# A change to a kernel

A Trainium2 kernel in raw Bass. Each change is traced through the code before it is run; then its result is given, and at the end why.

## The inputs

The reference program's inputs, by name, type and shape:

~~~text
L0_attn_hidden_states: float32 [8, 256, 256]
L0_attn_Wq: float32 [2048, 256]
L0_attn_Wk: float32 [512, 256]
L0_attn_Wv: float32 [512, 256]
L0_attn_Wo: float32 [256, 2048]
L0_attn_bo: float32 [256]
L0_ffn_Wg: float32 [8, 256, 256]
L0_ffn_Wu: float32 [8, 256, 256]
L0_ffn_Wd: float32 [8, 256, 256]
L0_ffn_Ga: float32 [2, 256, 64]
L0_ffn_Gb: float32 [2, 64, 256]
L0_ffn_Ua: float32 [2, 256, 64]
L0_ffn_Ub: float32 [2, 64, 256]
L0_ffn_Da: float32 [2, 256, 64]
L0_ffn_Db: float32 [2, 64, 256]
L0_ffn_Wr: float32 [256, 8]
L0_ffn_temperature: float32 [1]
L1_attn_Wq: float32 [256, 192]
L1_attn_Wk: float32 [256, 192]
L1_attn_Wv: float32 [256, 384]
L1_attn_Wa: float32 [256, 6]
L1_attn_Wb: float32 [256, 6]
L1_attn_Wg: float32 [256, 384]
L1_attn_Wo: float32 [384, 256]
L1_attn_conv_wq: float32 [192, 4]
L1_attn_conv_wk: float32 [192, 4]
L1_attn_conv_wv: float32 [384, 4]
L1_attn_A_log: float32 [6]
L1_attn_dt_bias: float32 [6]
L1_attn_norm_weight: float32 [64]
L1_ffn_gate_W: float32 [6, 256]
L1_ffn_W1: float32 [6, 256, 176]
L1_ffn_b1: float32 [6, 176]
L1_ffn_W2: float32 [6, 176, 256]
L1_ffn_b2: float32 [6, 256]
~~~

## The kernel

This version passes the check below. Parts that the changes do not touch are left out, as marked.

~~~python
import math
from contextlib import ExitStack
import concourse.bass as bass
from concourse import mybir
from concourse.alu_op_type import AluOpType as ALU
ACT = mybir.ActivationFunctionType
F32 = mybir.dt.float32
BF16 = mybir.dt.bfloat16
F32R = mybir.dt.float32r
I32 = mybir.dt.int32
AX_X = mybir.AxisListType.X
P = 128
BATCH, SEQ, HID = 8, 256, 256
TOKENS = BATCH * SEQ
TILES = TOKENS // P
DC = HID // P
# ... lines 17 to 27 left out
        self.ident = sb("ident", [P, P])
# ... lines 29 to 66 left out
class Ahead:
# ... lines 68 to 77 left out
        self.high, self.low = [[sb(x, [P, DC, GROUP], F32R)] for x in ("high", "low")]
# ... lines 79 to 94 left out
    def root(self, act, S):
# ... lines 96 to 100 left out
        nc.scalar.activation(self.r0[:], self.lnv[:], ACT.Exp, scale=-0.5).then_inc(S["ln_root_ready"], 1)
# ... lines 102 to 120 left out
    def take_high(self, act, S, bank, c, slot):
        act.wait_ge(S["ln_turned"], c + 1)
        self.nc.scalar.copy(self.high[slot][:, c, :], bank).then_inc(S["ln_high_ready"], 1)
        self.nc.scalar.copy(self.xnT[slot][:, c, :], bank).then_inc(S["ln_high_ready"], 1)
# ... lines 125 to 133 left out
def attention(nc, r, ahead, next_weights, hidden, w_q, w_k, w_v, w_o, b_o):
    with ExitStack() as ctx:
# ... lines 136 to 139 left out
        ps = ctx.enter_context(nc.psum_tensor("a_ps", [P, 8, 512], F32))
# ... lines 141 to 176 left out
        with nc.sbuf_tensor("a_raw", [P, len(BLOCKS_AT), DC, WCOLS], F32) as raw, nc.Block() as block:
# ... lines 178 to 203 left out
            def _(act):
                ahead.root(act, L)
                for j in range(2):
                    act.wait_ge(w_loaded[j], 16)
                    nc.scalar.copy(w_high[:, :, BLOCKS_AT[j]:BLOCKS_AT[j] + WCOLS], raw[:, j]).then_inc(w_rounded, 1)
                for c in range(DC):
                    ahead.take_high(act, L, ps[:, OTB[c], :], c, 0)
                for j in range(2, len(BLOCKS_AT)):
                    act.wait_ge(w_loaded[j], 16)
                    nc.scalar.copy(w_high[:, :, BLOCKS_AT[j]:BLOCKS_AT[j] + WCOLS], raw[:, j]).then_inc(w_rounded, 1)
# ... lines 214 to 227 left out
        def round_(i, following, split_weights=False):
            with nc.Block() as block:
# ... lines 230 to 235 left out
                def _(dve):
                    done = [0]
                    def link(ins):
                        done[0] += 1
                        ins.then_inc(dve_done, 1)
# ... lines 241 to 313 left out
                def _(act):
                    def take(job, dst):
                        act.wait_ge(proj_ready, job + 1)
                        nc.scalar.copy(dst, ps[:, PROJ[job % 2], :]).then_inc(proj_taken, 1)
# ... lines 318 to 334 left out
                    def copy_oT(h):
# ... lines 336 to 338 left out
                        nc.scalar.copy(oT[:, 0, h % HALF, :], ps[:, OTB[h % 2], :]).then_inc(oT_copied, 1)
                    def weight_highs(k):
                        heads = slice(k * SPLIT_HEADS, (k + 1) * SPLIT_HEADS)
                        act.wait_ge(wo_loaded, 16)
                        nc.scalar.copy(wo_high[:, heads, :], wo[:, heads, :]).then_inc(wo_rounded, 1)
# ... lines 344 to 356 left out
                def _(pe):
# ... lines 358 to 360 left out
                    high, low = ahead.high[0], ahead.low[0]
# ... lines 362 to 460 left out
NE, FE, RANK, NLORA = 8, 256, 64, 2
# ... lines 462 to 474 left out
def experts(nc, r, ahead, gate_up_weights, Wd, Ga, Gb, Ua, Ub, Da, Db, Wr, temperature):
    with ExitStack() as ctx:
# ... lines 477 to 480 left out
        ps = ctx.enter_context(nc.psum_tensor("b_ps", [P, 8, 512], F32))
# ... lines 482 to 485 left out
        low = sb("low", [P, 2, NE, DC, FE], F32R)
# ... lines 487 to 509 left out
        class Router:
# ... lines 511 to 519 left out
            def sigmoid(self, act):
                act.wait_ge(R["z_ready"], 1)
                nc.scalar.activation(ez[:], z[:], ACT.Exp, scale=-1.0).then_inc(R["ez_ready"], 1)
            def weightings(self, act):
                act.wait_ge(R["dist_ready"], 1)
                nc.scalar.activation(zw[:], dist[:], ACT.Exp, scale=-1.0 / 0.1).then_inc(R["exps_ready"], 1)
                nc.scalar.activation(fb[:], dist[:], ACT.Exp, scale=-1.0 / 0.3).then_inc(R["exps_ready"], 1)
            def link(self, dve, ins):
                self.done += 1
                ins.then_inc(R["route_chain"], 1)
# ... lines 530 to 587 left out
        with before_rounds, nc.Block() as block:
# ... lines 589 to 660 left out
            def _(act):
                def highs(k, e):
# ... lines 663 to 665 left out
                    nc.scalar.copy(dst[:, EXPERT_ORDER[e]], src[:, EXPERT_ORDER[e]]).then_inc(split_done, 1)
# ... lines 667 to 684 left out
        def round_(i, slot, following):
            router = Router(1 - slot)
            with nc.Block() as block:
# ... lines 688 to 744 left out
                def _(act):
# ... lines 746 to 751 left out
                    def mid_highs(e):
                        if e >= 2:
                            act.wait_ge(down_ready, 2 * (e - 1))
                        for m in range(FC):
                            act.wait_ge(product_ready, FC * e + m + 1)
                            nc.scalar.copy(mid[:, 0, e % 2, m, :], product[:, m, :]).then_inc(mid_high_ready, 1)
# ... lines 758 to 838 left out
DH, DK, DV = 6, 32, 64
KEYS, VALS = DH * DK, DH * DV
TAPS = 4
SUB = 16
BLOCKS = P // SUB
HALVES = SEQ // P
UNITS = DH * HALVES
# ... lines 846 to 848 left out
JOBS = tuple((j * P, P) for j in range((2 * KEYS + VALS) // P))
QK_JOBS = 2 * KEYS // P
ATANH_TERMS = 8
class NormAll:
# ... lines 853 to 901 left out
    def root(self, act, part, first, end):
# ... lines 903 to 906 left out
        nc.scalar.activation(self.r0[:, first:end], self.lnv[:, first:end], ACT.Exp, scale=-0.5
# ... lines 908 to 910 left out
    def turn(self, pe, ps, ident, g):
        if g >= 2:
            pe.wait_ge(self.copied, DC * (g - 1))
        for t in range(g * GROUP_TILES, (g + 1) * GROUP_TILES):
            nth = t - self.start
            pe.wait_ge(self.xn_ready, nth + 1)
            for c in range(DC):
                at = (t % GROUP_TILES) * P
                mm = self.nc.tensor.transpose(ps[:, self.bank(g, c), at:at + P],
                                              self.xn[:, nth % self.RING, c * P:(c + 1) * P], ident[:])
            mm.then_inc(self.turned, 1)
    def copy(self, act, ps, g):
        act.wait_ge(self.turned, GROUP_TILES * (g + 1) - self.start)
        for c in range(DC):
            self.nc.scalar.copy(self.xnT[:, c, g * GROUP:(g + 1) * GROUP], ps[:, self.bank(g, c), :]
                                ).then_inc(self.copied, 1)
    def copy_first(self, act, first_xnT):
        for c in range(DC):
            self.nc.scalar.copy(self.xnT[:, c, 0:GROUP], first_xnT[:, c, :]).then_inc(self.copied, 1)
# ... lines 930 to 935 left out
PER_BATCH = {
    "tap_ready": len(JOBS), "job_ready": len(JOBS), "conv_step": (TAPS - 1) * len(JOBS), "silu_done": len(JOBS),
    "square_ready": QK_JOBS, "a_spread": 16 * (1 + DH),
# ... lines 939 to 945 stand in the diff
    "root_ready": 2, "gated": 1, "o_done": 1, "oT_ready": 2, "oT_copied": 2, "out_ready": 2, "out_added": 1,
}
def at(name, b, v):
    return b * PER_BATCH[name] + v
def delta(nc, r, n, w_q, w_k, w_v, w_a, w_b, w_g, w_o, conv_q, conv_k, conv_v, a_log, dt_bias, norm_weight):
    with ExitStack() as ctx:
# ... lines 952 to 955 left out
        ps = ctx.enter_context(nc.psum_tensor("c_ps", [P, 8, 512], F32))
# ... lines 957 to 967 left out
        off_blocks = sb("off_blocks", [P, 1, P])
# ... lines 969 to 973 left out
        beta = sb("beta", [P, TILES, DH])
# ... lines 975 to 977 left out
        chan = sb("chan", [P, len(JOBS), SEQ])
        square = sb("square", [P, QK_JOBS, SEQ])
# ... lines 980 to 983 left out
        S = {x: sem(x) for x in PER_BATCH}
        def load_weights(sp):
            def row(a, m):
                return a.rearrange("(a n) -> a n", a=1).to_broadcast([P, m])
# ... lines 988 to 991 left out
            loads = [(win[:, :, 0:P], w_q[:, 0:P].rearrange("(c p) n -> p c n", p=P)),
# ... lines 993 to 998 left out
                     (taps[:, QK_JOBS:, :], conv_v.rearrange("(j p) n -> p j n", p=P)),
# ... lines 1000 to 1028 left out
        decays(nc, r, n, ps, S, win, wo, normw, taps, chan, square, a_all, g_all, xnT, wab, dtb, neg_rate, beta, a_dram,
               g_dram, gates_loaded, loaded, masks, load_weights, make_masks,
               (blocks, even_neg, odd_neg, off_blocks, head_ones, own, urep, inv))
        batches(nc, r, n, ps, S, win, wgate, wo, taps, qk_scale, eps, blocks, even_neg, odd_neg, off_blocks, head_ones, own,
                urep, inv, xnT, beta, a_dram, g_dram, state, chan, square, kq, a_all, g_all)
def spread_decays(nc, sp, a_dram, g_dram, a_all, g_all, batch, signal):
    sp.dma_start(a_all[:].rearrange("p h t -> p (h t)"), a_dram[batch].to_broadcast([P, DH * SEQ])
                 ).then_inc(signal, 16)
    for h in range(DH):
        rows = slice((h % 4) * DK, (h % 4 + 1) * DK)
        cols = slice(h * P, (h + 1) * P)
        sp.dma_start(g_all[rows, h // 4, :], g_dram[batch, cols].to_broadcast([DK, P])).then_inc(signal, 16)
SPREADS = 16 * (1 + DH)
class Channels:
    def __init__(self, nc, S, ps, banks, win, taps, chan, square, xnT):
        self.nc, self.S, self.ps, self.banks = nc, S, ps, banks
        self.win, self.taps, self.chan, self.square, self.xnT = win, taps, chan, square, xnT
# ... lines 1046 to 1051 left out
        nc, S = self.nc, self.S
# ... lines 1053 to 1059 left out
    def tap(self, act, b, j):
        m = JOBS[j][1]
        act.wait_ge(self.S["job_ready"], at("job_ready", b, self.through(j)))
        self.nc.scalar.activation(self.chan[0:m, j, :], self.place(j), ACT.Copy,
                                  scale=self.taps[0:m, j, TAPS - 1:TAPS]).then_inc(self.S["tap_ready"], 1)
# ... lines 1065 to 1074 left out
    def silu(self, act, b, j):
        m = JOBS[j][1]
        act.wait_ge(self.S["conv_step"], at("conv_step", b, (TAPS - 1) * (j + 1)))
        self.nc.scalar.activation(self.chan[0:m, j, :], self.chan[0:m, j, :], ACT.Silu
                                  ).then_inc(self.S["silu_done"], 1)
    def squares(self, pool, b, j):
        m = JOBS[j][1]
        pool.wait_ge(self.S["silu_done"], at("silu_done", b, j + 1))
        self.nc.gpsimd.tensor_tensor(self.square[0:m, j, :], self.chan[0:m, j, :], self.chan[0:m, j, :], ALU.mult
                                     ).then_inc(self.S["square_ready"], 1)
LOADS, GATE_LOADS = 14, 4
CONVS = len(JOBS) * (TAPS - 1)
def decays(nc, r, n, ps, S, win, wo, normw, taps, chan, square, a_all, g_all, xnT, wab, dtb, neg_rate, beta_all, a_dram,
           g_dram, gates_loaded, loaded, masks, load_weights, make_masks, consts):
    blocks, even_neg, odd_neg, off_blocks, head_ones, own, urep, inv = consts
    with ExitStack() as ctx:
# ... lines 1091 to 1107 left out
        with nc.Block() as block:
# ... lines 1109 to 1119 left out
            def _(act):
# ... lines 1121 to 1130 left out
                nc.scalar.activation(u[:], u[:], ACT.Exp, scale=-1.0).then_inc(exps_ready, 1)
                nc.scalar.activation(beta_all[:], ab[:, :, DH:], ACT.Exp, scale=-1.0).then_inc(exps_ready, 1)
# ... lines 1133 to 1171 left out
            def _(dve):
                done = [0]
                def link(ins):
                    done[0] += 1
                    ins.then_inc(chained, 1)
# ... lines 1177 to 1214 left out
                nc.vector.tensor_tensor(poly[:], poly[:], neg_rate[:].to_broadcast(TH), ALU.mult).then_inc(a_in, 1)
# ... lines 1216 to 1218 left out
                for g in range(GROUPS):
                    ins = nc.vector.tensor_copy(
# ... lines 1221 to 1223 left out
                for b in range(BATCH):
                    nc.vector.tensor_tensor_scan(gT[:, b, :], aT[:, HALVES * b + 1, :], zeros_row[:], 1.0,
# ... lines 1226 to 1232 left out
def batches(nc, r, n, ps, S, win, wgate, wo, taps, qk_scale, eps, blocks, even_neg, odd_neg, off_blocks, head_ones, own,
            urep, inv, xnT, beta, a_dram, g_dram, state, chan, square, kq, a_all, g_all):
    with ExitStack() as ctx:
# ... lines 1236 to 1240 left out
        rnorm = sb("rnorm", [P, QK_JOBS, SEQ])
        E = sb("E", [P, DH, HALVES, P])
        start_at = sb("start_at", [P, DH, HALVES, P])
# ... lines 1244 to 1247 left out
        right = sb("right", [P, 2, HALVES, SET])
        gate = sb("gate", [P, 2, HALVES, DH, DV])
        aq = sb("aq", [P, 2, UNITS, 2, P])
        low = sb("low", [P, 2, UNITS, P])
        tdT = sb("tdT", [P, UNITS, P])
        nN, nT, n2T = [sb(x, [P, UNITS, P]) for x in ("nN", "nT", "n2T")]
        y, z = [sb(x, [P, HALVES, SET]) for x in ("y", "z")]
# ... lines 1255 to 1258 left out
        o = sb("o", [P, HALVES, DH, DV])
        ms = sb("ms", [P, HALVES, DH, 1])
        oT = r.first_xnT[:].rearrange("p c t -> p (c t)")[:, 0:HALVES * VALS].rearrange(
            "p (k c t) -> p k c t", k=HALVES, t=P)
        n.start = 0
        NORM_BANKS, N_BANKS, SCORE_BANKS, K_BANK, V_BANKS = (0, 1), (2, 3, 4), (0, 1), 2, (3, 4)
        L_BANKS, SET_BANKS, O_BANKS, JOB_BANKS, GATE_BANKS = (0, 1, 2), (5, 6), (3, 5), (7, 7, 4), (2, 6)
        PAIRS = DH // 2
# ... lines 1267 to 1269 left out
        channels = Channels(nc, S, ps, JOB_BANKS, win, taps, chan, square, xnT)
# ... lines 1271 to 1285 left out
        def normalise_channels(engine, eng, b, part, sem_name):
            j, first, end, hs, kind = part
# ... lines 1288 to 1290 left out
            eng.tensor_tensor(kq[0:end - first, hs, kind, :], chan[first:end, j, :], rnorm[first:end, j, :],
                              ALU.mult).then_inc(S[sem_name], 1)
        def spread_inverse(eng, p, sem_name):
            us = slice(p * 2 * HALVES, (p + 1) * 2 * HALVES)
            eng.tensor_tensor(
                tdT[:, us, :].rearrange("p u (b t) -> p u b t", b=BLOCKS),
                inv[:, us, 1:SUB + 1].rearrange("p u (o t) -> p u o t", o=1).to_broadcast(
                    [P, 2 * HALVES, BLOCKS, SUB]),
                blocks[:].rearrange("p (o b k) -> p o b k", o=1, k=1).to_broadcast(
                    [P, 2 * HALVES, BLOCKS, SUB]), ALU.mult).then_inc(S[sem_name], 1)
        def run(b, f, *args):
            if 0 <= b < BATCH:
                f(b, *args)
        def inside(b):
            return 0 <= b < BATCH
        with nc.Block() as block:
            @block.sync
            def _(sp):
                for c in range(1, BATCH):
                    m = c - 1
                    sp.wait_ge(S["e_ready"], at("e_ready", m, DH))
# ... lines 1312 to 1315 left out
            def _(pool):
# ... lines 1317 to 1319 left out
                def decayed_keys(m):
# ... lines 1321 to 1325 left out
                    for hs in range(2):
                        nc.gpsimd.tensor_tensor(kqg[:, m % 2, hs], kq[:, hs, :, P:SEQ],
                                                g_all[:, hs:hs + 1, :].to_broadcast([P, 2, P]), ALU.mult
                                                ).then_inc(S["kqg_ready"], 1)
                def gated_outputs(d):
                    pool.wait_ge(S["saved"], at("saved", d, 2))
                    pool.wait_ge(S["gate_taken"], at("gate_taken", d, 2))
                    nc.gpsimd.tensor_tensor(o[:], o[:], gate[:, d % 2], ALU.mult).then_inc(S["gated"], 1)
                    pool.wait_ge(S["root_ready"], at("root_ready", d, 2))
# ... lines 1335 to 1371 stand in the diff
            def _(dve):
                def scan(m, h):
                    dve.wait_ge(S["a_spread"], at("a_spread", m + 1, 0))
                    dve.wait_ge(S["beta_ready"], at("beta_ready", m, 1))
                    nc.vector.tensor_tensor_scan(E[:, h].rearrange("p t k -> p (t k)"), a_all[:, h, :],
                                                 start_at[:, h].rearrange("p t k -> p (t k)"), 0.0,
                                                 ALU.mult, ALU.add).then_inc(S["e_ready"], 1)
                def keys_by_token(m):
                    dve.wait_ge(S["e_ready"], at("e_ready", m, DH))
                    dve.wait_ge(S["kg_ready"], at("kg_ready", m, 2))
                    nc.vector.tensor_tensor(ktok[:, m % 2], ps[:, K_BANK, 0:KEYS].rearrange("p (h k) -> p h k", h=DH),
                                            E[:, :, 0, P - 1:P].to_broadcast([P, DH, DK]), ALU.mult
                                            ).then_inc(S["ktok_ready"], 1)
                def products(m, h):
                    dve.wait_ge(S["e_ready"], at("e_ready", m, h + 1))
                    dve.wait_ge(S["scores_ready"], at("scores_ready", m, h + 1))
                    nc.vector.tensor_tensor(
                        aq[:, m % 2, h * HALVES:(h + 1) * HALVES],
# ... lines 1390 to 1395 stand in the diff
                        rows = slice(32 * q, 32 * q + 32)
                        ins = nc.vector.scalar_tensor_tensor(diag[rows],
                                                             aq[rows, m % 2, :, 0, 32 * q + SUB:32 * q + 32],
                                                             odd_neg[rows], diag[rows], ALU.mult, ALU.add)
                    ins.then_inc(S["folded"], 1)
                def shuffles(m):
                    dve.wait_ge(S["folded"], at("folded", m, 1))
                    for k in range(SUB - 1):
                        ins = nc.vector.stream_shuffle(urep[:, 1 + k, :, k + 1:SUB], diag[:, :, k + 1:SUB],
                                                       [k] * SUB + [SUB + k] * SUB)
                    ins.then_inc(S["folded"], 1)
# ... lines 1407 to 1454 left out
                def add_out(d):
                    dve.wait_ge(S["out_ready"], at("out_ready", d, HALVES))
                    xt = r.x[:, d * HALVES:(d + 1) * HALVES, :].rearrange("p a d -> p (a d)")
                    nc.vector.tensor_tensor(xt, xt, ps[:, DONE_BANK, :], ALU.add).then_inc(S["out_added"], 1)
                def convolve(c, first, to):
                    for q in range(first, to):
                        channels.conv(dve, c, q)
                def keys(m):
                    for part in KEYS_AT:
                        normalise_channels(dve, nc.vector, m, part, "kq_vector")
                def columns(m, first, to):
                    for t in range(first, to):
# ... lines 1467 to 1477 stand in the diff
                        n.normalise(dve, r.x, 0, n.RING)
                    if d == LAST:
                        n.normalise(dve, r.x, n.RING, EARLY_TILES)
# ... lines 1481 to 1492 stand in the diff
                    run(m, products, 4)
                    run(m, products, 5)
                    run(m, fold_odd)
# ... lines 1496 to 1499 left out
                    run(c, convolve, 6, 7)
                    run(m, columns, 2, 3)
                    run(c, convolve, 7, 8)
                    run(m, columns, 3, 4)
                    run(c, convolve, 8, 9)
# ... lines 1505 to 1514 stand in the diff
                    run(m, column_sum, 8)
                    run(c, convolve, 10, 11)
                    run(m, column_product, 9)
                    run(s, step, 3, 0)
                    run(m, column_sum, 9)
                    run(c, convolve, 11, 12)
                    run(s, step, 3, 1)
                    run(m, column_product, 10)
                    run(c, convolve, 12, 13)
# ... lines 1524 to 1526 left out
                    run(c, convolve, 13, 14)
                    run(m, column_sum, 11)
                    run(c, convolve, 14, 15)
# ... lines 1530 to 1532 left out
                    run(c, convolve, 15, 16)
# ... lines 1534 to 1536 left out
                    run(c, convolve, 16, 17)
                    run(m, column_product, 14)
                    run(d, add_out)
                    run(m, column_sum, 14)
                    run(c, keys)
                    run(m, column_product, 15)
                    run(c, convolve, 17, 18)
# ... lines 1544 to 1549 stand in the diff
            def _(act):
                def gate_silu(m, k):
                    act.wait_ge(S["gates_ready"], at("gates_ready", m, k + 1))
                    if m >= 2:
                        act.wait_ge(S["gated"], at("gated", m - 2, 1))
                    nc.scalar.activation(gate[:, m % 2, k].rearrange("p h v -> p (h v)"),
                                         ps[:, GATE_BANKS[k], 0:VALS], ACT.Silu).then_inc(S["gate_taken"], 1)
                def norm_ln(m, j):
                    act.wait_ge(S["norms_ready"], at("norms_ready", m, min(2 * (j // 2) + 2, QK_JOBS)))
                    nc.scalar.activation(rnorm[:, j, :],
                                         ps[:, NORM_BANKS[j // 2], (j % 2) * SEQ:(j % 2 + 1) * SEQ],
                                         ACT.Ln, scale=(float(DK), 1.0, qk_scale[:])[j]).then_inc(S["ln_ready"], 1)
                def norm_exp(m, j):
                    act.wait_ge(S["ln_ready"], at("ln_ready", m, j + 1))
                    nc.scalar.activation(rnorm[:, j, :], rnorm[:, j, :], ACT.Exp, scale=-0.5
                                         ).then_inc(S["rnorm_ready"], 1)
                def norm_roots(m):
                    for j in range(QK_JOBS):
                        norm_ln(m, j)
                    for j in range(QK_JOBS):
# ... lines 1570 to 1573 left out
                def values_by_token(m, k):
                    act.wait_ge(S["vT_ready"], at("vT_ready", m, k + 1))
                    if k == 0:
                        nc.scalar.copy(right[:, m % 2, 0, 0:VALS], ps[:, V_BANKS[0], 0:VALS]
                                       ).then_inc(S["v_ready"], 1)
                    else:
                        w = (DH - 1) * DV
                        nc.scalar.copy(wides(right[:, m % 2, 1])[:, :, 0:DV],
                                       ps[:, V_BANKS[1], 0:w].rearrange("p (h v) -> p h v", v=DV)
                                       ).then_inc(S["v_ready"], 1)
                        nc.scalar.copy(right[:, m % 2, 0, VALS:VALS + DV], ps[:, V_BANKS[1], w:VALS]
                                       ).then_inc(S["v_ready"], 1)
                def second_keys(m):
                    act.wait_ge(S["kT_ready"], at("kT_ready", m, 1))
                    w = (DH - 1) * DK
                    nc.scalar.copy(wides(right[:, m % 2, 1])[:, :, DV:WIDE],
                                   ps[:, K_BANK, KEYS:KEYS + w].rearrange("p (h k) -> p h k", k=DK)
                                   ).then_inc(S["kg_ready"], 1)
                    nc.scalar.copy(right[:, m % 2, 0, VALS + DV:SET], ps[:, K_BANK, KEYS + w:2 * KEYS]
                                   ).then_inc(S["kg_ready"], 1)
                def copy_n(b, q):
                    dst, scale = ((nT, -1.0), (nN, 1.0), (n2T, -1.0))[q // PAIRS]
                    p = q % PAIRS
                    act.wait_ge(S["n_ready"], at("n_ready", b, q + 1))
                    nc.scalar.mul(dst[:, p * 2 * HALVES:(p + 1) * 2 * HALVES, :].rearrange("p u t -> p (u t)"),
                                  ps[:, N_BANKS[q % 3], :], scale).then_inc(S["n_copied"], 1)
                def fold_even(m):
                    act.wait_ge(S["aq_ready"], at("aq_ready", m, DH))
                    if m >= 1:
                        act.wait_ge(S["folded"], at("folded", m, 0))
                    for q in range(P // 32):
                        rows = slice(32 * q, 32 * q + 32)
# ... lines 1606 to 1615 stand in the diff
                                   ).then_inc(S["z_copied"], 1)
                def copy_y(b, s):
                    act.wait_ge(S["y_ready"], at("y_ready", b, s + 1))
                    nc.scalar.copy(y[:, s, 0:WIDTHS[s]], ps[:, SET_BANKS[s], 0:WIDTHS[s]]
                                   ).then_inc(S["y_copied"], 1)
                def solved_keys(b):
                    act.wait_ge(S["step_done"], at("step_done", b, 2 * STEPS - 2))
                    w = (DH - 1) * DK
                    nc.scalar.copy(wk[:, 0:w].rearrange("p (h k) -> p h k", k=DK), wides(y[:, 1])[:, :, DV:WIDE]
                                   ).then_inc(S["wk_ready"], 1)
                    nc.scalar.copy(wk[:, w:KEYS], y[:, 0, VALS + DV:SET]).then_inc(S["wk_ready"], 1)
                def copy_wkT(b):
                    act.wait_ge(S["wkT_ready"], at("wkT_ready", b, 1))
                    nc.scalar.copy(wkT[:, 0, :], ps[:, SET_BANKS[1], 0:P]).then_inc(S["wkT_copied"], 1)
                    nc.scalar.copy(wkT[0:KEYS - P, 1, :], ps[0:KEYS - P, SET_BANKS[1], P:2 * P]
                                   ).then_inc(S["wkT_copied"], 1)
                def squares(b, half):
                    act.wait_ge(S["o_ready"], at("o_ready", b, half + 1))
                    if half:
                        act.wait_ge(S["summed"], at("summed", b, 1))
                    elif b >= 1:
                        act.wait_ge(S["summed"], at("summed", b, 0))
                    nc.scalar.activation(osq[:].rearrange("p h v -> p (h v)"), ps[:, O_BANKS[half], 0:VALS],
                                         ACT.Square).then_inc(S["osq_ready"], 1)
                def save_output(b, half):
                    if b >= 1:
                        act.wait_ge(S["oT_ready"], at("oT_ready", b - 1, HALVES))
                    nc.scalar.copy(o[:, half].rearrange("p h v -> p (h v)"), ps[:, O_BANKS[half], 0:VALS]
                                   ).then_inc(S["saved"], 1)
                def root(d):
                    act.wait_ge(S["summed"], at("summed", d, HALVES))
                    nc.scalar.activation(ms[:], ms[:], ACT.Ln, bias=eps[:], scale=1.0 / DV).then_inc(S["root_ready"], 1)
                    act.wait_ge(S["root_ready"], at("root_ready", d, 1))
                    nc.scalar.activation(ms[:], ms[:], ACT.Exp, scale=-0.5).then_inc(S["root_ready"], 1)
                def copy_oT(d, half):
                    act.wait_ge(S["oT_ready"], at("oT_ready", d, half + 1))
                    nc.scalar.copy(oT[:, half].rearrange("p c t -> p (c t)"), ps[:, TURNED_BANKS[half], 0:VALS]
                                   ).then_inc(S["oT_copied"], 1)
                nc.scalar.preload_act_table_set("natural_log_exp_and_others")
                norm_roots(0)
                for t in range(BATCH + 2):
                    c, m, s, d = t + 1, t, t - 1, t - 2
                    if s == LAST:
                        nc.scalar.preload_act_table_set("natural_log_exp_and_others")
                        n.root(act, 0, 0, EARLY_TILES)
                    run(c, channels_free)
                    for j in (0, 1):
                        if inside(c):
                            channels.tap(act, c, j)
                    for q in range(PAIRS + 1):
                        run(s, copy_n, q)
                    if d == LAST:
                        n.copy(act, ps, 0)
                    run(d, copy_oT, 0)
                    run(d, copy_oT, 1)
                    if d == LAST:
                        n.copy(act, ps, 1)
                        n.copy(act, ps, 2)
                    run(s, copy_n, PAIRS + 1)
                    run(s, copy_n, PAIRS + 2)
                    run(m, fold_even)
                    if inside(c):
                        channels.silu(act, c, 0)
                        channels.silu(act, c, 1)
                    for q in range(2 * PAIRS, 3 * PAIRS):
# ... lines 1681 to 1683 left out
                    if inside(c):
                        channels.tap(act, c, 2)
                    run(m, second_keys)
                    run(s, copy_z, 0)
                    run(s, copy_z, 1)
                    run(m, values_by_token, 0)
# ... lines 1690 to 1703 stand in the diff
                    run(s, save_output, 0)
                    if inside(m):
                        nc.scalar.preload_act_table_set("natural_log_exp_and_others")
                    run(c, norm_roots)
                    run(s, squares, 1)
# ... lines 1709 to 1712 left out
                    if inside(c):
                        for j in range(QK_JOBS, len(JOBS)):
                            channels.silu(act, c, j)
            @block.tensor
            def _(pe):
# ... lines 1718 to 1724 stand in the diff
                def all_norms(m):
                    for j in range(QK_JOBS):
                        norms(m, j)
                def scores(m, first):
# ... lines 1729 to 1733 left out
                    for k in range(HALVES):
                        for h in (first, first + 1):
# ... lines 1736 to 1739 left out
                            if k == HALVES - 1:
                                mm.then_inc(S["scores_ready"], 1)
                def turn_keys(m):
# ... lines 1743 to 1746 left out
                    nc.tensor.transpose(ps[:, K_BANK, 0:P], kq[:, 0, 0, 0:P], r.ident[:])
                    nc.tensor.transpose(ps[:, K_BANK, P:KEYS], kq[0:rows, 1, 0, 0:P], r.ident[0:rows, 0:rows])
                    nc.tensor.transpose(ps[:, K_BANK, KEYS:KEYS + P], kqg[:, m % 2, 0, 0, :], r.ident[:])
                    nc.tensor.transpose(ps[:, K_BANK, KEYS + P:2 * KEYS], kqg[0:rows, m % 2, 1, 0, :],
                                        r.ident[0:rows, 0:rows]).then_inc(S["kT_ready"], 1)
                def turn_values(m, k):
                    pe.wait_ge(S["silu_done"], at("silu_done", m, len(JOBS)))
                    if m >= 1:
                        pe.wait_ge(S["n_copied"], at("n_copied", m - 1, 8 + k))
                    for c in range(VALS // P):
                        mm = nc.tensor.transpose(ps[:, V_BANKS[k], c * P:(c + 1) * P],
                                                 chan[:, QK_JOBS + c, half_cols(k)], r.ident[:])
                    mm.then_inc(S["vT_ready"], 1)
                def turn_low(m, p):
                    pe.wait_ge(S["aq_ready"], at("aq_ready", m, (5, 6, 6)[p]))
                    if p == 2:
                        pe.wait_ge(S["ktok_ready"], at("ktok_ready", m, 1))
                    for u in range(2 * HALVES):
                        mm = nc.tensor.transpose(ps[:, L_BANKS[p], u * P:(u + 1) * P],
# ... lines 1766 to 1772 stand in the diff
                                              start=(c == 0), stop=(c == DC - 1))
                    mm.then_inc(S["gates_ready"], 1)
                def job(c, j):
                    if j == 0:
                        pe.wait_ge(S["conv_step"], at("conv_step", c - 1, (TAPS - 1) * 4))
                    if j == 0 and c >= 4:
                        pe.wait_ge(S["out_added"], at("out_added", c - 4, 1))
                    if j == 4:
                        pe.wait_ge(S["v_ready"], at("v_ready", c - 1, 3))
# ... lines 1782 to 1789 stand in the diff
                    elif kind == 0:
                        pe.wait_ge(S["td_pool"], at("td_pool", b, p))
                    if q == 1 and b >= 1:
                        pe.wait_ge(S["saved"], at("saved", b - 1, 1))
                    if q == 2 and b + 1 < BATCH:
                        pe.wait_ge(S["conv_step"], at("conv_step", b + 1, CONVS))
                    if kind:
                        pe.wait_ge(S["n_copied"], at("n_copied", b, q - 2))
                    if kind == 2:
                        pe.wait_ge(S["n_copied"], at("n_copied", b, PAIRS + p + 1))
                    for k in range(2 * HALVES):
                        u = p * 2 * HALVES + k
                        lhsT, rhs_ = ((low[:, b % 2, u, :], tdT[:, u, :]), (tdT[:, u, :], low[:, b % 2, u, :]),
                                      (nN[:, u, :], nT[:, u, :]))[kind]
# ... lines 1804 to 1806 left out
                def multiply(s, mat, src, signal, kept=False, onto=False):
                    for i, (h, half, cols) in enumerate(rights(s)):
                        for rows in HALF_ROWS:
                            mm = nc.tensor.matmul(ps[rows, SET_BANKS[s], cols], mat[:, h * HALVES + half, rows],
# ... lines 1811 to 1813 left out
                def solve_blocks(b, s):
# ... lines 1815 to 1818 left out
                    pe.wait_ge(S["gate_taken"], at("gate_taken", b, 2))
                    multiply(s, tdT, right[:, b % 2, s], "y_ready", kept=True)
                def step(b, k, s):
                    if k == 0:
                        pe.wait_ge(S["y_copied"], at("y_copied", b, s + 1))
                        pe.wait_ge(S["n_copied"], at("n_copied", b, PAIRS))
                        multiply(s, nT, y[:, s], "step_ready", onto=True)
                        return
                    pe.wait_ge(S["n_copied"], at("n_copied", b, 3 * PAIRS))
# ... lines 1828 to 1839 left out
                def turn_solved_keys(b):
                    pe.wait_ge(S["wk_ready"], at("wk_ready", b, 2))
                    nc.tensor.transpose(ps[:, SET_BANKS[1], 0:P], wk[:, 0:P], r.ident[:])
                    nc.tensor.transpose(ps[0:KEYS - P, SET_BANKS[1], P:2 * P], wk[:, P:KEYS], r.ident[:]
# ... lines 1844 to 1852 left out
                def outputs(b, half):
# ... lines 1854 to 1860 left out
                    for h in range(DH):
                        src = x1[:, head_cols(h)] if half else y[:, 0, head_cols(h)]
                        for rows in HALF_ROWS:
                            mm = nc.tensor.matmul(ps[rows, O_BANKS[half], head_cols(h)],
                                                  aq[:, b % 2, h * HALVES + half, 1, rows], src, start=not half,
                                                  stop=True, skip_group_check=bool(half))
                    mm.then_inc(S["o_ready"], 1)
                def turn_out(d, half):
                    pe.wait_ge(S["o_done"], at("o_done", d, 1))
                    if half and d + 1 < BATCH:
                        pe.wait_ge(S["gate_taken"], at("gate_taken", d + 1, 2))
                    of = o[:, half].rearrange("p h v -> p (h v)")
                    for c in range(VALS // P):
                        mm = nc.tensor.transpose(ps[:, TURNED_BANKS[half], c * P:(c + 1) * P],
                                                 of[:, c * P:(c + 1) * P], r.ident[:])
# ... lines 1876 to 1887 left out
                for t in range(BATCH + 2):
# ... lines 1889 to 1897 left out
                    if d == LAST:
                        pe.wait_ge(S["saved"], at("saved", LAST, 2))
                        n.turn(pe, ps, r.ident, 0)
# ... lines 1901 to 1946 left out
def routed(nc, r, n, packed, w_gate, out):
    with ExitStack() as ctx:
# ... lines 1949 to 1952 left out
        ps = ctx.enter_context(nc.psum_tensor("d_ps", [P, 8, 512], F32))
# ... lines 1954 to 1970 left out
        S = {x: sem(x) for x in names}
        slot_loaded = [sem(f"slot_loaded{j}") for j in range(ROUND_BATCHES * TOP)]
        LOGITS, SPREAD = 4, 5
        with nc.Block() as block:
# ... lines 1975 to 1991 left out
            def _(act):
# ... lines 1993 to 1996 left out
                nc.scalar.activation(prob[:], prob[:], ACT.Exp, scale=1.0 / SEQ).then_inc(exp_ready, 1)
# ... lines 1998 to 2005 left out
            def _(dve):
                done = [0]
                def link(ins):
                    done[0] += 1
                    ins.then_inc(route_done, 1)
# ... lines 2011 to 2019 left out
                nc.vector.tensor_tensor(prob[:], logits, top[:].to_broadcast(BE), ALU.subtract).then_inc(shifted, 1)
# ... lines 2021 to 2177 left out
~~~

## The check

Each version is built for the chip and then run in the instruction-level simulator with its race detector on. The run must end, and the outputs must be finite and agree with the reference within bounds. A version can fail by a data race, a semaphore race, a deadlock, NaN or inf, wrong values, a read of memory that it has not written, or a refusal by the build. The simulator fills memory that was never written with NaN and refuses most reads of bytes that still belong to an earlier tile.

## Change 1, to the kernel above

~~~diff
--- before.py
+++ after.py
@@ -939,7 +939,7 @@
     "norms_ready": QK_JOBS, "ln_ready": QK_JOBS, "rnorm_ready": QK_JOBS, "kq_pool": 2, "kq_vector": 2, "kqg_ready": 2,
     "e_ready": DH, "beta_ready": 1, "scores_ready": DH, "aq_ready": DH, "even_folded": 1, "folded": 2, "inv_step": 2 * (SUB - 1),
     "td_vector": 1, "td_pool": 2, "kT_ready": 1, "kg_ready": 2, "ktok_ready": 1, "vT_ready": 2, "v_ready": 3,
-    "lT_ready": 3, "low_copied": 3, "l_ready": 3, "gates_ready": 2, "gate_taken": 2,
+    "lT_ready": 3, "l_ready": 3, "gates_ready": 2, "gate_taken": 2,
     "n_ready": 9, "n_copied": 9, "y_ready": 2, "y_copied": 2, "z_copied": 2, "step_ready": 8, "step_done": 6, "state_ready": 1,
     "state_copied": 1, "wk_ready": 2, "wkT_ready": 1, "wkT_copied": 2, "ks_ready": 1, "x1_ready": 1, "o_ready": 2,
     "osq_ready": 2, "saved": 2, "summed": 2,
@@ -1335,37 +1335,16 @@
                     pool.wait_ge(S["gated"], at("gated", d, 1))
                     nc.gpsimd.tensor_tensor(o[:], o[:], ms[:].to_broadcast([P, HALVES, DH, DV]), ALU.mult
                                             ).then_inc(S["o_done"], 1)
-                def scan_starts(m):
-                    if m >= 1:
-                        pool.wait_ge(S["e_ready"], at("e_ready", m - 1, DH))
-                    nc.gpsimd.tensor_tensor(
-                        start_at[:], r.ident[:].rearrange("p (h k t) -> p h k t", h=1, k=1).to_broadcast([P, DH, HALVES, P]),
-                        beta[:, m * HALVES:(m + 1) * HALVES, :].rearrange("p k (h o) -> p h k o", o=1).to_broadcast(
-                            [P, DH, HALVES, P]), ALU.mult).then_inc(S["beta_ready"], 1)
-                def off_diagonals(m):
-                    for p in range(PAIRS):
-                        pool.wait_ge(S["low_copied"], at("low_copied", m, p + 1))
-                        us = low[:, m % 2, p * 2 * HALVES:(p + 1) * 2 * HALVES, :]
-                        nc.gpsimd.tensor_tensor(us, us, off_blocks[:].to_broadcast([P, 2 * HALVES, P]), ALU.mult
-                                                ).then_inc(S["l_ready"], 1)
-                def all_squares(c):
-                    pool.wait_ge(S["norms_ready"], at("norms_ready", c - 1, QK_JOBS))
-                    for j in range(QK_JOBS):
-                        channels.squares(pool, c, j)
                 def inverses(m):
                     pool.wait_ge(S["inv_step"], at("inv_step", m, 2 * (SUB - 1)))
                     if m >= 1:
                         pool.wait_ge(S["y_ready"], at("y_ready", m - 1, 2))
                     for p in range(1, PAIRS):
                         spread_inverse(nc.gpsimd, p, "td_pool")
-                scan_starts(0)
                 queries(0)
                 for t in range(BATCH + 2):
                     run(t - 2, gated_outputs)
                     run(t, decayed_keys)
-                    run(t + 1, scan_starts)
-                    run(t + 1, all_squares)
-                    run(t, off_diagonals)
                     run(t + 1, queries)
                     run(t, inverses)
             @block.vector
@@ -1390,6 +1369,12 @@
                         ps[:, SCORE_BANKS[h % 2], :].rearrange("p (k c t) -> p k c t", k=HALVES, c=2),
                         E[:, h].rearrange("p k (c t) -> p k c t", c=1).to_broadcast([P, HALVES, 2, P]),
                         ALU.mult).then_inc(S["aq_ready"], 1)
+                def off_diagonal(m, p):
+                    dve.wait_ge(S["lT_ready"], at("lT_ready", m, p + 1))
+                    nc.vector.tensor_tensor(low[:, m % 2, p * 2 * HALVES:(p + 1) * 2 * HALVES, :],
+                                            ps[:, L_BANKS[p], :].rearrange("p (t k) -> p t k", k=P),
+                                            off_blocks[:].to_broadcast([P, 2 * HALVES, P]), ALU.mult
+                                            ).then_inc(S["l_ready"], 1)
                 def fold_odd(m):
                     dve.wait_ge(S["even_folded"], at("even_folded", m, 1))
                     for q in range(P // 32):
@@ -1467,11 +1452,10 @@
                         column_product(m, t)
                         column_sum(m, t)
                 keys(0)
+                for h in range(3):
+                    scan(0, h)
                 for t in range(BATCH + 2):
                     c, m, s, d = t + 1, t, t - 1, t - 2
-                    run(m, scan, 0)
-                    run(m, scan, 1)
-                    run(m, scan, 2)
                     if s == LAST:
                         n.statistics(dve, r.x, 0, 0, EARLY_TILES)
                         n.newton(dve, 0, 0, EARLY_TILES)
@@ -1481,12 +1465,12 @@
                         n.sum_batches(dve, 0)
                         n.sum_batches(dve, 1)
                     run(m, products, 0)
-                    run(c, convolve, 0, 1)
                     run(m, products, 1)
+                    run(c, convolve, 0, 2)
                     run(m, scan, 3)
+                    run(c, convolve, 2, 3)
+                    run(m, products, 2)
                     run(m, scan, 4)
-                    run(c, convolve, 1, 3)
-                    run(m, products, 2)
                     run(m, scan, 5)
                     run(m, products, 3)
                     run(c, convolve, 3, 6)
@@ -1505,10 +1489,14 @@
                     run(s, step, 1, 0)
                     run(m, columns, 4, 5)
                     run(s, step, 1, 1)
-                    run(m, columns, 5, 7)
+                    run(m, off_diagonal, 0)
+                    run(m, columns, 5, 6)
+                    run(m, off_diagonal, 1)
+                    run(m, columns, 6, 7)
                     run(s, step, 2, 0)
                     run(m, column_product, 7)
                     run(s, step, 2, 1)
+                    run(m, off_diagonal, 2)
                     run(m, column_sum, 7)
                     run(m, column_product, 8)
                     run(c, convolve, 9, 10)
@@ -1544,6 +1532,8 @@
                     run(m, column_sum, 15)
                     run(s, mean_square, 1)
                     run(m, first_inverse)
+                    for h in range(3):
+                        run(c, scan, h)
                     if d == LAST:
                         n.sum_batches(dve, 2)
             @block.scalar
@@ -1606,10 +1596,18 @@
                         ins = nc.scalar.activation(diag[rows], aq[rows, m % 2, :, 0, 32 * q:32 * q + SUB], ACT.Copy,
                                                    scale=even_neg[rows])
                     ins.then_inc(S["even_folded"], 1)
-                def copy_low(m, p):
-                    act.wait_ge(S["lT_ready"], at("lT_ready", m, p + 1))
-                    nc.scalar.copy(low[:, m % 2, p * 2 * HALVES:(p + 1) * 2 * HALVES, :].rearrange("p u t -> p (u t)"),
-                                   ps[:, L_BANKS[p], :]).then_inc(S["low_copied"], 1)
+                def scan_starts(m):
+                    if m >= 1:
+                        act.wait_ge(S["e_ready"], at("e_ready", m - 1, DH))
+                    for h in range(DH):
+                        for k in range(HALVES):
+                            ins = nc.scalar.activation(start_at[:, h, k, :], r.ident[:], ACT.Copy,
+                                                       scale=beta[:, m * HALVES + k, h:h + 1])
+                    ins.then_inc(S["beta_ready"], 1)
+                def all_squares(c):
+                    for j in range(QK_JOBS):
+                        act.wait_ge(S["silu_done"], at("silu_done", c, j + 1))
+                        nc.scalar.activation(square[:, j, :], chan[:, j, :], ACT.Square).then_inc(S["square_ready"], 1)
                 def copy_z(b, s):
                     act.wait_ge(S["step_ready"], at("step_ready", b, s + 1))
                     nc.scalar.copy(z[:, s, 0:WIDTHS[s]], ps[:, SET_BANKS[s], 0:WIDTHS[s]]
@@ -1690,14 +1688,12 @@
                     run(m, values_by_token, 1)
                     if inside(c):
                         channels.tap(act, c, 3)
-                    run(m, copy_low, 0)
-                    run(m, copy_low, 1)
+                    run(c, scan_starts)
                     if inside(c):
                         channels.silu(act, c, 2)
-                    run(m, copy_low, 2)
-                    if inside(c):
                         channels.tap(act, c, 4)
                         channels.tap(act, c, 5)
+                    run(c, all_squares)
                     run(s, solved_keys)
                     run(s, copy_wkT)
                     run(s, squares, 0)
@@ -1718,7 +1714,7 @@
                 def norms(m, j):
                     pe.wait_ge(S["square_ready"], at("square_ready", m, j + 1))
                     if m >= 1:
-                        pe.wait_ge(S["low_copied"], at("low_copied", m - 1, j // 2 + 1))
+                        pe.wait_ge(S["l_ready"], at("l_ready", m - 1, j // 2 + 1))
                     nc.tensor.matmul(ps[:, NORM_BANKS[j // 2], (j % 2) * SEQ:(j % 2 + 1) * SEQ],
                                      head_ones[:], square[:, j, :], start=True, stop=True
                                      ).then_inc(S["norms_ready"], 1)
@@ -1766,7 +1762,7 @@
                                                  aq[:, m % 2, p * 2 * HALVES + u, 0, :], r.ident[:])
                     mm.then_inc(S["lT_ready"], 1)
                 def gates(m, k):
-                    pe.wait_ge(S["low_copied"], at("low_copied", m, PAIRS))
+                    pe.wait_ge(S["l_ready"], at("l_ready", m, PAIRS))
                     tokens = slice(m * SEQ + k * P, m * SEQ + (k + 1) * P)
                     for c in range(DC):
                         mm = nc.tensor.matmul(ps[:, GATE_BANKS[k], 0:VALS], xnT[:, c, tokens], wgate[:, c, :],
@@ -1782,8 +1778,6 @@
                     channels.job(pe, c, j)
                 def n_product(b, q):
                     kind, p = divmod(q, PAIRS)
-                    if kind == 0:
-                        pe.wait_ge(S["l_ready"], at("l_ready", b, p + 1))
                     if q == 0:
                         pe.wait_ge(S["td_vector"], at("td_vector", b, 1))
                         pe.wait_ge(S["gate_taken"], at("gate_taken", b, 1))
~~~

### Trace

1. The hunks, in the diff's order.
   - Semaphore table: `low_copied` goes; `l_ready` stays at 3 per batch.
   - Pool: `scan_starts`, `off_diagonals` and `all_squares` go, with the call `scan_starts(0)` before the loop and three `run` lines inside it.
   - DVE: a new `off_diagonal(m, p)` reads PSUM `L_BANKS[p]` (0, 1, 2) and writes `low[:, m % 2]`.
   - DVE order: `scan(0, 0..2)` moves ahead of the loop, `scan(c, 0..2)` moves to the end of a trip, and convolutions, products and scans are reshuffled.
   - ACT: `copy_low` goes; `scan_starts` (writes `start_at`, increments `beta_ready`) and `all_squares` (writes `square`, increments `square_ready`) arrive, called with `c`.
   - PE: `norms` and `gates` wait on `l_ready` in place of `low_copied`; `n_product` loses its `l_ready` wait.

2. Operands of `off_diagonal`. One input is `ps[:, L_BANKS[p], :]`, viewed as [128, 4, 128]; the other is `off_blocks`, [128, 1, 128] broadcast to [128, 4, 128] with `2 * HALVES` = 4. The output `low[:, m % 2, 4p:4p+4, :]` is [128, 4, 128]. The Trainium skill's PSUM page allows a VectorE instruction one tensor input from PSUM, and there is exactly one here. The operand forms are legal.

3. Does losing the `l_ready` wait let `n_product` read `low` too early? At q = 0 it still does `pe.wait_ge(S["gate_taken"], at("gate_taken", b, 1))`. ACT increments that only after `gates_ready` for b, which comes from `gates(b, 0)` on PE. That call first waits `at("l_ready", m, PAIRS)` = 3b + 3, so all three writes of `low` for batch b are complete before q = 0. The later q follow on the same queue. The removed wait was covered by `gates`.

4. Banks 0, 1 and 2 after the reader moves from ACT to DVE. `norms(m, j)` writes bank `j // 2` and waits `l_ready` for m - 1 at `j // 2 + 1`: j = 0, 1 need 3m - 2, which is the read of bank 0; j = 2 needs 3m - 1, the read of bank 1. `gates(m, 0)` writes bank 2 after count 3m + 3. DVE issues p = 0, 1, 2 in order and the increment is attached to the reading instruction. The reads of `L_BANKS` are therefore finished before those writers start.

5. Overwriting `low`: `off_diagonal(m, p)` overwrites slot m % 2, last read by the products of batch m - 2. It waits `lT_ready` from `turn_low(m, p)`, and PE runs that after the products of m - 2, which belong to the trip before. The Trainium skill's TensorE page says matmuls start and complete in program order. That closes the reuse.

6. `start_at`, the buffer with a new writer. Its reader is `scan(m, h)`, with `dve.wait_ge(S["beta_ready"], at("beta_ready", m, 1))`. With `"beta_ready": 1` in the table, batch 0 needs the value 1, batch 1 needs 2, and batch 7 needs 8. Which instruction brings it to 1?

7. In the passing version Pool ran `scan_starts(0)` before its loop, giving 1, and then `run(t + 1, scan_starts)` gave 2 at t = 0 and 8 at t = 6. The diff deletes both. On ACT, the lines before the loop are the table preload, `norm_roots(0)`, then `for t in range(BATCH + 2):`, printed with no gap. The sole call is `run(c, scan_starts)` with c = t + 1. At t = 0 it prepares batch 1, at t = 3 batch 4, at t = 6 batch 7; at t = 7, `run` drops c = 8. Seven calls are made, and none is for batch 0.

8. Could a left-out line supply it? Unprinted lines are unchanged, and the ACT function `scan_starts` is new, so an unchanged ACT line cannot be its call. `start_at` is allocated inside `batches` and is not an argument of `decays`, so the earlier phase cannot fill it. An unseen increment of `beta_ready` elsewhere would also have let the passing version's scan run without its own `scan_starts`; no printed line makes one.

9. Following the first trip on DVE: `keys(0)`, then `scan(0, 0)`. Its first wait is `a_spread` at `at("a_spread", 1, 0)`, 112; its second is `beta_ready >= 1`, with the counter at 0. DVE stops there, and `e_ready` stays 0.

10. Following ACT at t = 0: `norm_roots(0)`, the first two taps of batch 1, then `run(m, fold_even)` with m = 0, which waits `at("aq_ready", 0, DH)` = 6. Those increments come from `products(0, h)` on DVE, behind the stopped scan. ACT therefore stops before it reaches `run(c, scan_starts)`.

11. Would ACT release DVE if it got further? `scan_starts(1)` waits `at("e_ready", 0, DH)` = 6, whose increments come from the six scans of batch 0. The first of those is the stopped instruction. So the only printed producer of the value 1 waits on its own consumer: a cycle even without `fold_even`.

12. Pool and PE cannot break it. `decayed_keys`, `queries` and `inverses` sit on other counters, and Pool no longer touches `beta_ready`. On PE, `turn_low(0, 0)` waits `aq_ready` at 5, which also needs DVE. Neither engine increments `beta_ready` in any printed line.

13. Remaining places. `all_squares(c)` drops Pool's wait on `norms_ready` for c - 1. ACT has itself waited for those norms in `norm_ln` of `norm_roots(c - 1)`, which came earlier on its queue, so the old reads of `square` are finished. It also waits `silu_done` at `j + 1` before reading `chan`. For c = 1, both follow `norm_roots(0)`. The per-partition `scale=beta[:, m * HALVES + k, h:h + 1]` is a [128, 1] operand, which the Trainium skill's ScalarE page permits. `beta` is complete before this block's loop if the earlier phase ends there; the lines that join them are left out.

14. Weighing. The missing preparation of batch 0 is met on every schedule: DVE waits for `beta_ready` to reach 1, ACT waits on DVE's products, and the first remaining increment itself needs all six scans of batch 0. Unwritten `start_at` is never read, because the wait holds. The operand rules and the `low` and bank orders closed. The forecast is a hang at the first scan of batch 0.

Verdict before the run: it deadlocks (chance of passing: 3 in 100).

### Result

The version deadlocked.

~~~text
DeadlockException: Deadlock detected!
simulate(): machine quiescent with 53 timeline(s) still parked — deadlock:
  core 0 I-10319: parked on SemWait { wait: SyncWait { sync_type: semaphore, id: 194, ant_name: Some("c_aq_ready"), wait_mode: sem_ge_imm, wait_value: Some(2), wait_reg: None }, receive_overhead_ns: 29 }
  core 0 I-7417: parked on SemWait { wait: SyncWait { sync_type: semaphore, id: 191, ant_name: Some("c_e_ready"), wait_mode: sem_ge_imm, wait_value: Some(6), wait_reg: None }, receive_overhead_ns: 0 }
  core 0 I-7492: parked on SemWait { wait: SyncWait { sync_type: semaphore, id: 187, ant_name: Some("c_rnorm_ready"), wait_mode: sem_ge_imm, wait_value: Some(4), wait_reg: None }, receive_overhead_ns: 8 }
[cut]
~~~

## Trying a fix

Steps 6, 7 and 9 of the trace found this: no call prepares batch 0. The printed parks, `c_aq_ready` at 2, `c_e_ready` at 6 and `c_rnorm_ready` at 4, all lie behind the stopped `scan(0, 0)`; the message is cut, so its `beta_ready` wait is not shown.

~~~diff
--- before.py
+++ after.py
@@ -1651,4 +1651,5 @@
                                    ).then_inc(S["oT_copied"], 1)
                 nc.scalar.preload_act_table_set("natural_log_exp_and_others")
+                scan_starts(0)
                 norm_roots(0)
                 for t in range(BATCH + 2):
~~~

`scan_starts(0)` has no wait, so ACT writes `start_at` and brings `beta_ready` to 1; the seven calls in the loop then give 2 to 8. The call for batch 1 waits for six scans of batch 0, so neither the buffer nor the count is disturbed early. The risk is a second fault that the hang hid: PE's left-out order of `gates` against the steps, or a left-out reader of `E` when the scans of `c` now come earlier. Chance of passing: 85 in 100.

The patched version passed the check.

The pass confirms that batch 0's missing preparation was the fault. It tests no hunk alone, and the patched version was not run on a chip. The patch cures: it supplies the work and gives up no part of the change, though ACT's twelve activations now precede `norm_roots(0)`, on which `keys(0)` depends. By the printed order, a call directly after `norm_roots(0)` would also serve; that placing was not run. Placing the parks at 2 and 4 behind `scan(0, 0)` leans on left-out waits.

## Why change 1 failed

The rule comes from the code: a pipeline whose loop prepares batch `t + 1` needs batch 0 prepared before the loop, because `scan` waits for that signal. Until the change, Pool's call ahead of its loop did this.

A chip would hang too: the Trainium skill's page on debugging hangs lists unsatisfiable semaphore waits as a cause, and nothing printed would release DVE. Not run on a chip.

The trace in hindsight. The forecast was right, and steps 7, 9, 10 and 11 decided it; they hold. Recounted: `a_spread` at 16 * 7 = 112, `beta_ready` at 1, 2 and 8 for batches 0, 1 and 7, and seven calls for c = 1 to 7.

Step 5 rested on left-out PE call order, and step 13 on the left-out join with the earlier phase. Step 10 passed over `channels_free`, whose body is left out, without harm. The patched version's pass, with a single added line, shows that in the simulator the new order of `low` and the banks and the removed `l_ready` wait bring no failure together. The trace named no second fault.

To carry over. When a block moves to another engine in a software pipeline that prepares the next batch, check that its call before the loop moved too, by finding which instruction brings each counter to its first awaited value.
